# A change to a kernel

A Trainium2 kernel in raw Bass. Each change is traced through the code before it is run; then its result is given, and at the end why.

## The inputs

From the reference program:

~~~python
kernel_name = 'mk_decoder_postln_d2_seqx_r4_6eb10c'
~~~

The reference program's inputs, by name, type and shape:

~~~text
x: float32 [8, 256, 256]
ctx_1024: float32 [8, 256, 256]
fside_BxSxS2_0: float32 [8, 256, 256]
mask_BxS2_bf1: bool [8, 256]
mask_BxSxS2_ik1: int32 [8, 256, 256]
L0_attn_W: float32 [768, 256]
L0_attn_b: float32 [768]
L0_xattn_Wq: float32 [256, 256]
L0_xattn_Wk: float32 [256, 256]
L0_xattn_Wv: float32 [256, 256]
L0_xattn_Wo: float32 [256, 256]
L0_xattn_bo: float32 [256]
L0_xattn_g1: float32 [256]
L0_xattn_b1: float32 [256]
L0_xattn_g2: float32 [256]
L0_xattn_b2: float32 [256]
L0_ffn_n1_w: float32 [256]
L0_ffn_n2_w: float32 [256]
L0_ffn_wq: float32 [256, 256]
L0_ffn_wk: float32 [256, 256]
L0_ffn_wv: float32 [256, 256]
L0_ffn_wo: float32 [256, 256]
L0_ffn_qn_w: float32 [16]
L0_ffn_kn_w: float32 [16]
L0_ffn_gate_w: float32 [4, 256]
L0_ffn_e0_up: float32 [512, 256]
L0_ffn_e0_down: float32 [256, 512]
L0_ffn_e1_w1: float32 [512, 256]
L0_ffn_e1_w2: float32 [512, 256]
L0_ffn_e1_down: float32 [256, 512]
L0_ffn_e2_l1: float32 [512, 256]
L0_ffn_e2_l2: float32 [512, 512]
L0_ffn_e2_l3: float32 [512, 512]
L0_ffn_e2_l4: float32 [256, 512]
L0_ffn_e3_down: float32 [256, 256]
L0_ffn_e3_up: float32 [512, 256]
L0_ffn_e3_out: float32 [256, 512]
L1_attn_ln_w: float32 [256]
L1_attn_ln_b: float32 [256]
L1_attn_Wq: float32 [256, 256]
L1_attn_bq: float32 [256]
L1_attn_Wk: float32 [256, 256]
L1_attn_bk: float32 [256]
L1_attn_Wv: float32 [256, 256]
L1_attn_bv: float32 [256]
L1_attn_Wo: float32 [256, 256]
L1_attn_bo: float32 [256]
L1_xattn_wq_k: float32 [256, 256]
L1_xattn_wq_b: float32 [256]
L1_xattn_wk_k: float32 [256, 256]
L1_xattn_wk_b: float32 [256]
L1_xattn_wv_k: float32 [256, 256]
L1_xattn_wv_b: float32 [256]
L1_xattn_wo_k: float32 [256, 256]
L1_xattn_wo_b: float32 [256]
L1_ffn_wg: float32 [256, 8]
L1_ffn_w1: float32 [8, 256, 1024]
L1_ffn_b1: float32 [8, 1024]
L1_ffn_w2: float32 [8, 1024, 256]
L1_ffn_b2: float32 [8, 256]
~~~

## The kernel

This version passes the check below. Parts that the changes do not touch are left out, as marked.

~~~python
from contextlib import ExitStack
import numpy as np
import concourse.bass as bass
from concourse import mybir
F32 = mybir.dt.float32
BF16 = mybir.dt.bfloat16
I32 = mybir.dt.int32
U32 = mybir.dt.uint32
U8 = mybir.dt.uint8
ALU = mybir.AluOpType
ACT = mybir.ActivationFunctionType
AX = mybir.AxisListType
P = 128
B, S, C = 8, 256, 256
H, D = 16, 16
CC = C // P
TT = S // P
PAIRS = H // 2
LAYERS = 5
STREAMS = 2
HID = 512
E1, DFF, CAP = 8, 1024, int(1.25 * B * S / 8)
KEEP = 192
SKIP = C - KEEP
Q_PARTS = (0, 0, 1, 1, 0, 2)
K_PARTS = (0, 1, 0, 1, 2, 0)
ROWS = 16 * len(Q_PARTS)
SHIFT = 3
LOW = -1.0e30
CAUSAL = (0, 2)
SELF_LN = (1, 2, 3)
class Signal:
    def __init__(self, name, sem, known, step=1):
        self.name, self.sem, self.known, self.step, self.count = name, sem, known, step, 0
    def __call__(self, *label):
        self.count += self.step
        assert self.known["pass"] or not label or (self.name, label) not in self.known, label
        self.known[self.name, label] = self.count
        return self.sem, self.step
    def at(self, *label):
        assert not self.known["pass"] or (self.name, label) in self.known, (self.name, label)
        return self.sem, self.known.get((self.name, label), self.step)
def build(nc, t, known):
    outer = ExitStack()
    with outer:
        x5_dram = nc.dram_tensor("x5_rows", [B * S, C], F32, kind="Internal").ap()
        slots_dram = nc.dram_tensor("slot_rows", [E1 * CAP, C], F32, kind="Internal").ap()
        expert_dram = nc.dram_tensor("expert_rows", [E1 * CAP, C], F32, kind="Internal").ap()
        with ExitStack() as ctx:
            attention_layers(nc, ctx, t, known, x5_dram)
        with ExitStack() as ctx:
            routed_mixture(nc, ctx, t, known, x5_dram, slots_dram, expert_dram)
PARTS, SHIFTED, EXP = PAIRS, PAIRS + 1, PAIRS + 2
OVER = 3
def schedule():
    def between(s, l, at=OVER):
        n = l + 1
        if l == 0:
            steps = [["y"], ["y1"], ["w"], ["k"], ["stat"], ["norm"], [], ["T"], ["q"], ["v"], ["split"]]
        elif l == 1:
            steps = [["y"], ["y1"], ["yT"], ["w"], ["stat"], ["norm"], [], ["T"], ["q", "k"], ["again"], ["inverse", "v"],
                     ["spread", "split"]]
        elif l == 2:
            steps = [["y"], ["y1"], ["yT"], ["w"], ["stat"], ["norm"], ["Tf", "gate"], ["e0", "route"], ["e3a"], ["down"]]
        elif l == 3:
            steps = [["y"], ["y1"], ["yT"], ["w"], ["stat"], ["norm"], [], ["T"], ["k", "q"], ["v"], ["split"]]
        else:
            steps = [["y"], ["y1"], ["yT"], ["w"], ["stat"], ["norm"], [], ["out"]]
        layer = {"T": n, "q": n, "k": n, "v": n, "again": n, "inverse": n, "spread": n, "split": n}
        named = {"y1": ("y", s, l, 1), "Tf": ("T", s, "f", 0)}
        return {at + i: [named.get(x, (x, s, layer.get(x, l), 0)) for x in xs] for i, xs in enumerate(steps)}
    def begin(s, at=0):
        return {at: [("context", s, 0, 0), ("T", s, 0, 0)], at + 1: [("q", s, 0, 0)],
                PARTS: [("k", s, 0, 0)], SHIFTED: [("v", s, 0, 0), ("split", s, 0, 0)]}
    def after_experts(s, at=0):
        steps = [[("stat", s, "f", 0)], [("norm", s, "f", 0)], []] + [[(x, s, 3, 0)] for x in
                                                                      ("T", "q", "k", "v", "again", "split")]
        return {at + i: xs for i, xs in enumerate(steps)}
    def attend(s, l, other, before=None, last=True):
        for p in range(PAIRS):
            yield ("max", s, l, p)
            if before and p < OVER:
                yield ("exp", *before, PAIRS - OVER + p)
                yield ("mix", *before, PAIRS - OVER + p - 2)
                if p == OVER - 1:
                    yield ("mix", *before, PAIRS - 2)
                    yield ("mix", *before, PAIRS - 1)
            yield from other.get(p, ())
        yield ("parts", s, l, 0)
        yield from other.get(PARTS, ())
        yield ("shift", s, l, 0)
        yield from other.get(SHIFTED, ())
        for p in range(PAIRS if last else PAIRS - OVER):
            yield ("exp", s, l, p)
            if p >= 2:
                yield ("mix", s, l, p - 2)
            yield from other.get(EXP + p, ())
        if last:
            yield ("mix", s, l, PAIRS - 2)
            yield ("mix", s, l, PAIRS - 1)
    def experts(s, other, names):
        places = PLACES[len(names)]
        for n, (name, e) in enumerate(names):
            yield (name, s, 2, e)
            for k in places[n]:
                yield from other.get(k, ())
    FIRST = [("e2a", 0), ("e3b", 0), ("e2b", 0), ("down", 3), ("e2c", 0), ("e1a", 0), ("down", 2), ("e1b", 0),
             ("down", 1)]
    SECOND = [("e0", 0), ("e2a", 0), ("e3a", 0), ("down", 0), ("e2b", 0), ("e3b", 0), ("e2c", 0), ("down", 3),
              ("e1a", 0), ("down", 2), ("e1b", 0), ("down", 1)]
    PLACES = {9: [[0, 1], [2], [3], [4, 5], [6, 7], [], [], [], []],
              12: [[0], [1], [3], [4], [5], [6, 7], [8], [], [], [], [], []]}
    order = []
    for steps in begin(0).values():
        order += steps
    order += attend(0, 0, begin(1), last=False)
    order += attend(1, 0, between(0, 0), before=(0, 0), last=False)
    for l in (1, 2):
        order += attend(0, l, between(1, l - 1), before=(1, l - 1), last=False)
        order += attend(1, l, between(0, l), before=(0, l), last=l == 2)
    kept = {k: [x for x in v if x[0] not in ("e0", "e3a", "down")] for k, v in between(1, 2, 0).items()}
    order += experts(0, kept, FIRST)
    order += experts(1, after_experts(0), SECOND)
    order += attend(0, 3, after_experts(1), last=False)
    order += attend(1, 3, between(0, 3), before=(0, 3), last=False)
    order += attend(0, 4, between(1, 3), before=(1, 3), last=False)
    order += attend(1, 4, between(0, 4), before=(0, 4))
    for _, steps in sorted(between(1, 4).items()):
        order += steps
    return order
def attention_layers(nc, ctx, t, known, x5_dram):
    def sb(name, shape, dt=F32):
        return ctx.enter_context(nc.sbuf_tensor(name, shape, dt))
    work = []
    def signal(name, step=1):
        sem = ctx.enter_context(nc.semaphore(name))
        work.append(sem)
        return Signal(name, sem, known, step)
    ident = sb("ident", [P, P])
    ident_b = sb("ident_b", [P, P], BF16)
    causal_q = sb("causal_q", [P, P], BF16)
    causal_k = sb("causal_k", [P, P], BF16)
    rope_swap = sb("rope_swap", [P, P])
    head_sum = sb("head_sum", [P, H // CC])
    head_spread = sb("head_spread", [2 * H, 2 * CC, P])
    rope_cos = sb("rope_cos", [P, S])
    rope_sin = sb("rope_sin", [P, S])
    ones_row = sb("ones_row", [1, P], BF16)
    sum_cols = sb("sum_cols", [P, 32])
    neg_half = sb("neg_half", [P, 2, TT])
    eps_col = sb("eps_col", [P, 1])
    cols = sb("cols", [P, 32])
    rows = sb("rows", [P, 6, C])
    proj = sb("proj", [P, 19, CC, C])
# ... lines 155 to 162 left out
    downs = sb("downs", [P, 4, 4, KEEP])
    gate = sb("gate", [P, CC, 4])
    prefer = sb("prefer", [P, TT, 4])
    X = [sb(f"x{s}", [P, TT, C]) for s in range(STREAMS)]
    HB = [sb(f"h{s}", [P, TT, C]) for s in range(STREAMS)]
    HT = [sb(f"hT{s}", [P, CC, S]) for s in range(STREAMS)]
    T = [sb(f"t{s}", [P, TT, C]) for s in range(STREAMS)]
    QK = [sb(f"qk{s}", [P, 2, CC, S]) for s in range(STREAMS)]
    SP = sb("split", [P, 6, CC * S], BF16)
    QKS = [sb(f"stack{s}", [ROWS + SHIFT, H // 2, 2, 2, S], BF16) for s in range(STREAMS)]
    V = [sb(f"v{s}", [P, TT, H, 32]) for s in range(STREAMS)]
    GP = [sb(f"gp{s}", [P, TT, S]) for s in range(STREAMS)]
    NQ = [sb(f"nq{s}", [P, TT, S], BF16) for s in range(STREAMS)]
    NK = [sb(f"nk{s}", [P, TT, S], BF16) for s in range(STREAMS)]
    PR = sb("probs", [P, 5, 2, TT, S])
    HIDDEN = [PR[:, k, :, :, :].rearrange("p a b c -> p (a b) c") for k in range(5)]
# ... lines 179 to 182 left out
    ST = [sb(f"st{s}", [P, TT, 6]) for s in range(STREAMS)]
    MV = [sb(f"mv{s}", [P, TT, 2]) for s in range(STREAMS)]
    VE = [sb(f"ve{s}", [P, 2, TT]) for s in range(STREAMS)]
    RSTD = [sb(f"rstd{s}", [P, 2, TT]) for s in range(STREAMS)]
    MX = [sb(f"mx{s}", [P, H, TT]) for s in range(STREAMS)]
    MB = [sb(f"max_parts{s}", [P, TT, 2, SHIFT, H // 2], BF16) for s in range(STREAMS)]
    MT = [sb(f"mT{s}", [SHIFT * H, S], BF16) for s in range(STREAMS)]
    RS = [sb(f"rs{s}", [P, TT, H]) for s in range(STREAMS)]
    NR = [sb(f"nr{s}", [P, TT, 2 * H]) for s in range(STREAMS)]
    NT = [sb(f"nT{s}", [2 * H, S]) for s in range(STREAMS)]
    GT = [sb(f"gt{s}", [P, 10, TT, 4]) for s in range(STREAMS)]
    GM = [sb(f"gmx{s}", [P, 6, TT]) for s in range(STREAMS)]
    SLOT = [ctx.enter_context(nc.psum_tensor(f"slot{i}", [P, TT, S], F32)) for i in range(4)]
    BANK = [ctx.enter_context(nc.psum_tensor(f"bank{i}", [P, 2, S], F32)) for i in range(4)]
# ... lines 197 to 199 left out
    act_read = signal("act_read")
    dve_read = signal("dve_read")
    exped = signal("exped")
    maxed = signal("maxed")
# ... lines 204 to 215 left out
    consts_in = ctx.enter_context(nc.semaphore("consts_in"))
    weights_in = [ctx.enter_context(nc.semaphore(f"weights_in{l}")) for l in range(LAYERS + 1)]
    arrived = ctx.enter_context(nc.semaphore("arrived"))
    rounds_ended = ctx.enter_context(nc.semaphore("rounds_ended"))
    released = ctx.enter_context(nc.semaphore("released"))
    COL = {n: i for i, n in enumerate(
        ["g1", "b1", "g2", "b2", "n1", "n2", "lw", "lb", "bqA", "bkA", "bqD", "bkD", "bqE", "bkE", "qn"])}
    GAIN = {1: ("g1", "b1"), 2: ("n1", None), 3: ("lw", "lb"), "f": ("n2", None)}
    QB = {0: "bqA", 3: "bqD", 4: "bqE"}
    KB = {0: "bkA", 3: "bkD", 4: "bkE"}
    def col(name, c=0):
        i = 2 * COL[name] + c
        return cols[:, i:i + 1]
    VROW = {0: 0, 3: 2, 4: 4}
    OROW = {1: 1, 3: 3, 4: 5}
# ... lines 231 to 237 left out
    CONSTS = [(ident, "ident"), (rope_swap, "rope_swap"), (head_sum, "head_sum"), (head_spread, "head_spread"), (rope_cos, "rope_cos"),
              (rope_sin, "rope_sin"), (cols, "cols"), (rows, "rows"), (gate, "gate"), (prefer, "prefer")]
    EXPERTS = [(up0, "up0"), (l1, "l1"), (l2, "l2"), (downs, "downs"), (down3, "down3"), (l3, "l3"), (up3, "up3"),
# ... lines 241 to 258 left out
        def _(pool):
            pool.memset(neg_half[:, :, :], -0.5)
            pool.memset(eps_col[:, :], eps_f)
            pool.memset(sum_cols[:, 0:D], 0.0)
            pool.memset(sum_cols[:, D:32], 1.0)
        @block.vector
        def _(dve):
            for s in range(STREAMS):
                dve.memset(QKS[s][ROWS:ROWS + SHIFT, :, 1, :, :], 1.0)
            dve.memset(ones_row[:, :], 1.0)
            dve.wait_ge(consts_in, 16 * (len(CONSTS) + 2))
            dve.tensor_copy(ident_b[:, :], ident[:, :])
            dve.tensor_copy(causal_q[:, :], X[0][:, 0, 0:P])
            dve.tensor_copy(causal_k[:, :], X[0][:, 1, 0:P])
            for name in ("bqA", "bqD", "bqE", "qn"):
                at = cols[:, 2 * COL[name]:2 * COL[name] + (1 if name == "qn" else 2)]
                dve.tensor_scalar(at, at, 0.25, None, ALU.mult)
    block = ctx.enter_context(nc.Block())
    ROUNDS = B // STREAMS
    SCHEDULE = schedule()
    def finish(eng, i):
        eng.drain()
        eng.sem_inc(arrived, 1)
        eng.wait_ge(released, i + 1)
    def bank_of(*label):
        return BANK[known.get(("bank", label), 0)]
    def slot_of(*label):
        return SLOT[known.get(("slot", label), 0)]
    def mixing(s, l, p):
        return mixed.at(s, l, p) if p % 2 == 0 else bank_filled.at("o", s, l, p // 2)
    READER = {"T": act_read, "TC": act_read, "q": act_read, "k": act_read, "neg": act_read, "sums": act_read, "inverse": act_read, "q2": dve_read, "k2": dve_read, "o": act_read,
# ... lines 290 to 292 left out
    def reader(label):
        kind, s, l = label[:3]
        if kind == "v":
            return dve_read if l in VROW else act_read
        return READER[kind]
    @block.tensor
    def _(pe):
# ... lines 300 to 302 left out
        def bank(*label):
            at = turns["bank"] % 4
            turns["bank"] += 1
            if last_in_bank[at] is not None:
                pe.wait_ge(*reader(last_in_bank[at]).at(*last_in_bank[at]))
            last_in_bank[at] = label
            known["bank", label] = at
            return BANK[at]
        def slot(phase, *label):
            k = turns["slot"] % len(SLOT)
            turns["slot"] += 1
            if last_in_slot[k] is not None:
                was, lab = last_in_slot[k]
                pe.wait_ge(*(maxed if was == "max" else exped).at(*lab))
            last_in_slot[k] = (phase, label)
            known["slot", (phase, *label)] = k
            return SLOT[k]
        def transposes(label, src):
            ps = bank(*label)
            for c in range(CC):
                for tt in range(TT):
                    mm = pe.transpose(ps[:, c, tt * P:(tt + 1) * P], src[:, tt, c * P:(c + 1) * P], ident[:, :])
            mm.then_inc(*bank_filled(*label))
        def turn(s, l):
            if l == 0:
                pe.wait_ge(*x_in[s].at())
                transposes(("T", s, l), X[s])
                return
            pe.wait_ge(*dve_step.at("h", s, l))
            transposes(("T", s, l), X[s] if l == 4 else HB[s])
        def turn_context(s):
            pe.wait_ge(*dve_step.at("hc", s))
            transposes(("TC", s, 0), HB[s])
        def source(s, l):
            if l == 1:
                pe.wait_ge(*act_read.at("TC", s, 0))
                return GP[s]
            if l == 4:
                pe.wait_ge(*ctx_in[s].at(4))
                return T[s]
            return HT[s]
        def project(kind, s, l, w, src):
            ps = bank(kind, s, l)
            for co in range(CC):
                for ci in range(CC):
                    mm = pe.matmul(ps[:, co, :], proj[:, w, ci, co * P:(co + 1) * P], src[:, ci, :],
                                   start=ci == 0, stop=ci == CC - 1)
            mm.then_inc(*bank_filled(kind, s, l))
        def project_rows(kind, s, l, w, src):
            ps = bank(kind, s, l)
            for tt in range(TT):
                for ci in range(CC):
                    mm = pe.matmul(ps[:, tt, :], src[:, ci, tt * P:(tt + 1) * P], proj[:, w, ci, :],
                                   start=ci == 0, stop=ci == CC - 1)
            mm.then_inc(*bank_filled(kind, s, l))
        def rotary_partners(s, l):
            for n, kind in enumerate(("q", "k")):
                pe.wait_ge(*act_read.at(kind, s, l))
                ps = bank(kind + "2", s, l)
                pe.matmul(ps[:, :, :], rope_swap[:, :], QK[s][:, n, :, :], start=True, stop=True)\
                    .then_inc(*bank_filled(kind + "2", s, l))
        def head_sums(s):
            ps = bank("sums", s, 2)
            pe.wait_ge(*act_step.at("sqk", s))
            for tt in range(TT):
                for n in range(2):
                    for c in range(CC):
                        at = (n * CC + c) * (H // CC)
                        mm = pe.matmul(ps[:, tt, at:at + H // CC], (HB, T)[n][s][:, c, tt * P:(tt + 1) * P],
                                       head_sum[:, :], start=True, stop=True)
            mm.then_inc(*bank_filled("sums", s, 2))
        def turn_inverses(s):
            ps = bank("inverse", s, 2)
            pe.wait_ge(*dve_step.at("inverse", s))
            for tt in range(TT):
                mm = pe.transpose(ps[0:2 * H, 0, tt * P:(tt + 1) * P], NR[s][:, tt, :], ident[:, :])
            mm.then_inc(*bank_filled("inverse", s, 2))
        def spread_inverses(s):
            pe.wait_ge(*act_read.at("inverse", s, 2))
            for n, kind in enumerate(("q", "k")):
                ps = bank(kind + "2", s, 2)
                for c in range(CC):
                    mm = pe.matmul(ps[:, c, :], head_spread[:, n * CC + c, :], NT[s][:, :], start=True, stop=True)
                mm.then_inc(*bank_filled(kind + "2", s, 2))
# ... lines 387 to 406 left out
        def turn_maxima(s, l):
            ps = bank("neg", s, l)
            out = ps[:, 0, :].bitcast(BF16)
            pe.wait_ge(*dve_step.at("parts", s, l))
            for qt in range(TT):
                mm = pe.transpose(out[0:SHIFT * H, qt * P:(qt + 1) * P],
                                  MB[s][:, qt, :, :, :].rearrange("p a b c -> p (a b c)"), ident_b[:, :])
            mm.then_inc(*bank_filled("neg", s, l))
        def scores_for_exp(s, l, p):
            if p == 0:
                pe.wait_ge(*shift_in[s].at(l, 1))
            for h in (2 * p, 2 * p + 1):
                ps = slot("exp", s, l, h)
                for kt in range(TT):
# ... lines 421 to 427 left out
                    elif l == 4:
                        mm = pe.matmul(ps[:, kt, :], ident_b[:, :], NK[s][:, kt, :], start=False, stop=True)
                mm.then_inc(*slot_filled("exp", s, l, h))
        def mix_values(s, l, p):
            if p == 0:
# ... lines 433 to 459 left out
        def turn_outputs(s, l, qt):
            if qt == 0:
                pe.wait_ge(*act_read.at("o", s, l, PAIRS // 2 - 1))
            O = QK[s][:, :, :, :].rearrange("p a b c -> p (a b) c")
            ps = bank("y", s, l, qt)
            for g in range(4):
                mm = pe.transpose(ps[:, g // 2, (g % 2) * P:(g % 2 + 1) * P], O[:, g, qt * P:(qt + 1) * P],
                                  ident[:, :])
            mm.then_inc(*bank_filled("y", s, l, qt))
        def expert(kind, s, w, src, kc, halves=2):
            for half in range(halves):
                ps = bank(kind, s, 2, half)
                for j in range(2):
                    o = (2 * half + j) * P
                    for k in range(kc):
                        mm = pe.matmul(ps[:, j, :], w[:, k, o:o + P], src[:, k, :], start=k == 0, stop=k == kc - 1)
                mm.then_inc(*bank_filled(kind, s, 2, half))
        def expert_down(s, e, src):
            ps = bank("down", s, 2, e)
            for tt in range(TT):
                for k in range(4):
                    mm = pe.matmul(ps[:, tt, 0:KEEP], src[:, k, tt * P:(tt + 1) * P], downs[:, e, k, :],
                                   start=k == 0, stop=k == 3)
            mm.then_inc(*bank_filled("down", s, 2, e))
        with pe.Fori(0, ROUNDS) as i:
            for step, s, l, n in SCHEDULE:
# ... lines 486 to 515 left out
                elif step == "yT":
                    pe.wait_ge(*dve_read.at("y", s, l, TT - 1))
                    transposes(("yT", s, l), HB[s])
                elif step == "w" and l > 0:
                    pe.wait_ge(*act_read.at("yT", s, l))
                    project_rows("w", s, l, wo(l), HT[s])
                elif step == "gate":
# ... lines 523 to 525 left out
                    for tt in range(TT):
                        for ci in range(CC):
                            mm = pe.matmul(ps[:, tt, 0:4], HT[s][:, ci, tt * P:(tt + 1) * P], gate[:, ci, :],
                                           start=ci == 0, stop=ci == CC - 1)
                    mm.then_inc(*bank_filled("gate", s, 2))
                elif step == "e0":
                    expert("e0", s, up0, HT[s], 2)
# ... lines 533 to 542 left out
                elif step == "e3b":
                    pe.wait_ge(*act_read.at("e3a", s, 2, 0))
                    expert("e3b", s, up3, HIDDEN[4], 2)
                elif step == "e1a":
# ... lines 547 to 556 left out
    def _(act):
        free = {k: None for k in range(5)}
        def take(k, reader_is_through):
            if free[k] is not None:
                act.wait_ge(*free[k])
            free[k] = reader_is_through
        def read_turned(kind, s, l, dst, names):
            act.wait_ge(*bank_filled.at(kind, s, l))
            ps = bank_of(kind, s, l)
            if names is None:
                act.activation(dst[:, :, :], ps[:, :, :], ACT.Copy).then_inc(*act_read(kind, s, l))
                return
            gain, bias = names
            for c in range(CC):
                a = act.activation(dst[:, c, :], ps[:, c, :], ACT.Identity, scale=col(gain, c),
                                   bias=col(bias, c) if bias else 0.0)
            a.then_inc(*act_read(kind, s, l))
# ... lines 574 to 597 left out
        def exponentials(s, l, p):
            take(p % 3, mixing(s, l, p))
            for a in range(2):
                h = 2 * p + a
                act.wait_ge(*slot_filled.at("exp", s, l, h))
                ps = slot_of("exp", s, l, h)
                dst = PR[:, p % 3, a, :, :]
# ... lines 605 to 612 left out
        def hidden(kind, s, k, func, through, halves=2):
            take(k, through)
            for half in range(halves):
                act.wait_ge(*bank_filled.at(kind, s, 2, half))
                act.activation(HIDDEN[k][:, 2 * half:2 * half + 2, :], bank_of(kind, s, 2, half)[:, :, :], func)\
                   .then_inc(*act_read(kind, s, 2, half))
        with act.Fori(0, ROUNDS) as i:
            for step, s, l, n in SCHEDULE:
# ... lines 621 to 632 left out
                elif step == "again" and l == 2:
                    act.wait_ge(*bank_filled.at("sums", s, l))
                    act.activation(NR[s][:, :, :], bank_of("sums", s, l)[:, :, 0:2 * H], ACT.Sqrt, bias=eps_col[:, :],
                                   scale=1.0 / D).then_inc(*act_read("sums", s, l))
                elif step == "inverse":
                    act.wait_ge(*bank_filled.at("inverse", s, l))
                    act.activation(NT[s][:, :], bank_of("inverse", s, l)[0:2 * H, 0, :], ACT.Copy)\
                       .then_inc(*act_read("inverse", s, l))
                elif step == "shift":
                    act.wait_ge(*bank_filled.at("neg", s, l))
                    src = bank_of("neg", s, l)[:, 0, :].bitcast(BF16)[0:SHIFT * H, 0:S]
                    act.activation(MT[s][:, :], src, ACT.Copy).then_inc(*act_read("neg", s, l))
                elif step == "exp":
                    exponentials(s, l, n)
                elif step == "mix" and n % 2 == 1:
                    act.wait_ge(*bank_filled.at("o", s, l, n // 2))
                    O = QK[s][:, :, :, :].rearrange("p a b c -> p (a b) c")
                    act.activation(O[:, n // 2, :], bank_of("o", s, l, n // 2)[:, 0, :], ACT.Copy).then_inc(*act_read("o", s, l, n // 2))
                elif step == "yT":
                    read_turned("yT", s, l, HT[s], None)
                elif step == "route":
                    act.wait_ge(*dve_step.at("gate_sub", s))
                    act.activation(GT[s][:, 1, :, :], GT[s][:, 0, :, :], ACT.Exp).then_inc(*act_step("gate_exp", s))
                elif step == "e0":
                    hidden("e0", s, 3, ACT.Gelu, bank_filled.at("down", s, 2, 0))
                elif step == "e2a":
                    hidden("e2a", s, 0, ACT.Gelu, bank_filled.at("e2b", s, 2, 1))
                elif step == "e2b":
                    hidden("e2b", s, 1, ACT.Gelu, bank_filled.at("e2c", s, 2, 1))
                elif step == "e2c":
                    hidden("e2c", s, 0, ACT.Gelu, bank_filled.at("down", s, 2, 2))
                elif step == "e3a":
                    hidden("e3a", s, 4, ACT.Gelu, bank_filled.at("e3b", s, 2, 1), 1)
                elif step == "e3b":
                    hidden("e3b", s, 2, ACT.Gelu, bank_filled.at("down", s, 2, 3))
                elif step == "e1a":
                    hidden("e1a", s, 3, ACT.Silu, bank_filled.at("down", s, 2, 1))
            finish(act, i)
    @block.vector
    def _(dve):
        def then(ins):
            ins.then_inc(*dve_chain())
            dve.wait_ge(dve_chain.sem, dve_chain.count)
        def later(ins):
            ins.then_inc(*dve_chain())
            return dve_chain.count
        def read(count):
            dve.wait_ge(dve_chain.sem, count)
        def statistics(s, src, label, mean_square):
            for tt in range(TT):
                a = dve.bn_stats(ST[s][:, tt, :], src[:, tt, :])
            then(a)
            for tt in range(TT):
                a = dve.bn_aggr(MV[s][:, tt, :], ST[s][:, tt, :])
            if mean_square:
                then(a)
                then(dve.tensor_tensor(VE[s][:, 0, :], MV[s][:, :, 0], MV[s][:, :, 0], ALU.mult))
                a = dve.tensor_tensor(MV[s][:, :, 1], VE[s][:, 0, :], MV[s][:, :, 1], ALU.add)
            a.then_inc(*dve_step("stat", *label))
        def centred(s, src, dst, which):
            for tt in range(TT):
                a = dve.tensor_scalar(dst[:, tt, :], src[:, tt, :], MV[s][:, tt, 0:1], RSTD[s][:, which, tt:tt + 1],
                                      ALU.subtract, ALU.mult)
            return a
        def normalise(s, l, after):
            dve.wait_ge(*pool_step.at("rstd", s, l))
            if after in SELF_LN:
                centred(s, T[s], HB[s], 1).then_inc(*dve_step("h", s, after))
                centred(s, T[s], X[s], 0).then_inc(*dve_step("x", s, after))
            else:
                centred(s, T[s], X[s], 0).then_inc(*dve_step("h", s, after))
        def read_values(s, l):
            dve.wait_ge(*bank_filled.at("v", s, l))
            ps = bank_of("v", s, l)
            dve.wait_ge(*pool_step.at("v_zeros" if l == 4 else "v_ones", s))
            for tt in range(TT):
                a = dve.tensor_tensor(V[s][:, tt, :, 0:D], ps[:, tt, :].rearrange("p (h d) -> p h d", d=D),
                                      rows[:, VROW[l], :].rearrange("p (h d) -> p h d", d=D), ALU.add)
            a.then_inc(*dve_read("v", s, l))
        def partners(s, l):
            for n, kind in enumerate(("q", "k")):
                dve.wait_ge(*bank_filled.at(kind + "2", s, l))
                sin = rope_sin[:, :].unsqueeze(1).to_broadcast([P, CC, S])
                dve.tensor_tensor((HB, T)[n][s][:, :, :], bank_of(kind + "2", s, l)[:, :, :], sin, ALU.mult)\
                   .then_inc(*dve_read(kind + "2", s, l))
        def rotate(s, l):
            done = []
            for n, kind in enumerate(("q", "k")):
                dve.wait_ge(*dve_read.at(kind + "2", s, l))
                dve.wait_ge(*pool_step.at("cos" + kind, s, l))
                done.append(later(dve.tensor_tensor(QK[s][:, n, :, :], QK[s][:, n, :, :], (HB, T)[n][s][:, :, :],
                                                    ALU.add)))
            return done
        def normalise_heads(s, l):
            for n, kind in enumerate(("q", "k")):
                dve.wait_ge(*bank_filled.at(kind + "2", s, l))
                dve.wait_ge(*act_read.at(kind, s, l))
                dve.tensor_tensor(QK[s][:, n, :, :], QK[s][:, n, :, :], bank_of(kind + "2", s, l)[:, :, :], ALU.mult)\
                   .then_inc(*dve_read(kind + "2", s, l))
        def split(s, l):
            full = [QK[s][:, n, :, :].rearrange("p a b -> p (a b)") for n in range(2)]
            part = [[SP[:, 3 * n + j, :] for j in range(3)] for n in range(2)]
            whole = l in (2, 3)
            if not whole:
                for kind in "qk":
                    dve.wait_ge(*act_read.at(kind, s, l))
            else:
                done = rotate(s, l) if l == 3 else None
                for n in range(2):
                    if l == 3:
                        read(done[n])
                    else:
                        dve.wait_ge(*dve_read.at("qk"[n] + "2", s, l))
                first = []
                for n in range(2):
                    first.append( later(dve.tensor_copy(part[n][0], full[n])))
            rest = []
            for n in range(2):
                if whole:
                    read(first[n])
                rest.append(later(dve.tensor_tensor(full[n], full[n], part[n][0], ALU.subtract)))
            second = []
            for n in range(2):
                read(rest[n])
                second.append(later(dve.tensor_copy(part[n][1], full[n])))
            for n in range(2):
                read(second[n])
                a = dve.tensor_tensor(part[n][2], full[n], part[n][1], ALU.subtract)
            a.then_inc(*dve_step("split", s, l))
        def maximum(s, l, p):
            for h in (2 * p, 2 * p + 1):
                dve.wait_ge(*slot_filled.at("max", s, l, h))
                ps = slot_of("max", s, l, h)
                if l in CAUSAL:
                    for qt in range(TT):
                        a = dve.tensor_reduce(MX[s][:, h, qt:qt + 1], ps[:, qt, 0:(qt + 1) * P], AX.X, ALU.max)
                else:
                    a = dve.tensor_reduce(MX[s][:, h, :], ps[:, :, :], AX.X, ALU.max)
                a.then_inc(*maxed(s, l, h))
        def maxima_parts(s, l):
            m = MX[s][:, :, :].rearrange("p (h a) q -> p q a h", a=2)
            dve.wait_ge(*maxed.at(s, l, H - 1))
            then(dve.tensor_scalar(MB[s][:, :, :, 0, :], m, -1.0, None, ALU.mult))
            then(dve.tensor_tensor(m, m, MB[s][:, :, :, 0, :], ALU.add))
            then(dve.tensor_scalar(MB[s][:, :, :, 1, :], m, -1.0, None, ALU.mult))
            then(dve.tensor_tensor(m, m, MB[s][:, :, :, 1, :], ALU.add))
            dve.tensor_scalar(MB[s][:, :, :, 2, :], m, -1.0, None, ALU.mult).then_inc(*dve_step("parts", s, l))
        def outputs(s, l, qt):
            dve.wait_ge(*bank_filled.at("y", s, l, qt))
            ps = bank_of("y", s, l, qt)[:, :, :].rearrange("p a (b e) -> p (a b) e", e=32)
            then(dve.reciprocal(RS[s][:, qt, :].unsqueeze(2), ps[:, :, D:D + 1]))
            dst = HB[s][:, qt, :].rearrange("p (h d) -> p h d", d=D)
            dve.tensor_tensor(dst, ps[:, :, 0:D], RS[s][:, qt, :].unsqueeze(2).to_broadcast([P, H, D]), ALU.mult)\
               .then_inc(*dve_read("y", s, l, qt))
        def residual(s, l):
            t_, x_ = T[s][:, :, :], X[s][:, :, :]
            if l == 0:
                dve.wait_ge(*dve_read.at("y", s, l, TT - 1))
                then(dve.tensor_tensor(t_, x_, HB[s][:, :, :], ALU.add))
                return
            dve.wait_ge(*bank_filled.at("w", s, l))
            ps = bank_of("w", s, l)
            if l == 2:
                dve.tensor_copy(T[s][:, :, 0:SKIP], X[s][:, :, 0:SKIP])
                dve.tensor_tensor(T[s][:, :, SKIP:C], ps[:, :, SKIP:C], X[s][:, :, SKIP:C], ALU.add)\
                   .then_inc(*dve_read("w", s, l))
            else:
                dve.wait_ge(*pool_step.at("xb", s, l))
                dve.tensor_tensor(t_, ps[:, :, :], x_, ALU.add).then_inc(*dve_read("w", s, l))
            dve.wait_ge(*dve_read.at("w", s, l))
        def routing(s):
            g = lambda k: GT[s][:, k, :, :]
            m = lambda k: GM[s][:, k, :]
            wide = lambda k: GM[s][:, k, :].unsqueeze(2).to_broadcast([P, TT, 4])
            dve.wait_ge(*dve_read.at("gate", s, 2))
            then(dve.tensor_tensor(g(3), g(2), wide(0), ALU.is_equal))
            then(dve.tensor_tensor(g(3), g(3), prefer[:, :, :], ALU.mult))
# ... lines 810 to 828 left out
        def read_gate(s):
            dve.wait_ge(*bank_filled.at("gate", s, 2))
            dve.tensor_scalar(GT[s][:, 2, :, :], bank_of("gate", s, 2)[:, :, 0:4], 3.4028235e38, -3.4028235e38,
                              ALU.min, ALU.max).then_inc(*dve_read("gate", s, 2))
            dve.wait_ge(*dve_read.at("gate", s, 2))
            then(dve.tensor_reduce(GM[s][:, 0, :], GT[s][:, 2, :, :], AX.X, ALU.max))
            dve.tensor_tensor(GT[s][:, 0, :, :], GT[s][:, 2, :, :],
                              GM[s][:, 0, :].unsqueeze(2).to_broadcast([P, TT, 4]), ALU.subtract)\
               .then_inc(*dve_step("gate_sub", s))
        def add_expert(s, e):
            dve.wait_ge(*bank_filled.at("down", s, 2, e))
            ps = bank_of("down", s, 2, e)
            for tt in range(TT):
                acc = T[s][:, tt, SKIP:C]
                a = dve.scalar_tensor_tensor(out=acc, in0=ps[:, tt, 0:KEEP], scalar=GT[s][:, 9, tt, e:e + 1], in1=acc,
                                             op0=ALU.mult, op1=ALU.add)
            a.then_inc(*dve_read("down", s, 2, e))
            dve.wait_ge(*dve_read.at("down", s, 2, e))
        with dve.Fori(0, ROUNDS) as i:
            for step, s, l, n in SCHEDULE:
                if step == "context":
                    dve.wait_ge(*ctx_in[s].at(0))
                    statistics(s, HB[s], (s, "c"), False)
                    dve.wait_ge(*pool_step.at("rstd", s, "c"))
                    centred(s, HB[s], HB[s], 0).then_inc(*dve_step("hc", s))
                elif step == "v" and l in VROW:
                    read_values(s, l)
                elif step == "again" and l == 2:
                    dve.wait_ge(*act_read.at("sums", s, l))
                    dve.reciprocal(NR[s][:, :, :], NR[s][:, :, :]).then_inc(*dve_step("inverse", s))
                elif step == "spread":
                    normalise_heads(s, l)
                elif step == "again" and l == 3:
# ... lines 862 to 868 left out
                elif step == "exp" and l == 4:
# ... lines 870 to 873 left out
                    elif s == 1:
                        dve.wait_ge(*mixing(0, l, PAIRS - 2 + n))
                    dve.tensor_tensor(PR[:, 3 + n % 2, 0, :, :], PR[:, n % 3, 0, :, :], GP[s][:, :, :], ALU.mult)\
                       .then_inc(*dve_step("weighted", s, n))
# ... lines 878 to 896 left out
                elif step == "e1b":
                    for half in range(2):
# ... lines 899 to 901 left out
                        dve.tensor_tensor(hid, bank_of("e1b", s, 2, half)[:, :, :], hid, ALU.mult)\
                           .then_inc(*dve_read("e1b", s, 2, half))
                elif step == "down":
                    add_expert(s, n)
            finish(dve, i)
    @block.gpsimd
    def _(pool):
        def then(ins):
            ins.then_inc(*pool_chain())
            pool.wait_ge(pool_chain.sem, pool_chain.count)
        def inverse_roots(s, l, eps, again=None):
            pool.wait_ge(*dve_step.at("stat", s, l))
            a = pool.tensor_scalar(VE[s][:, 0, :], MV[s][:, :, 1], eps, None, ALU.add)
            n = 1
            if again is not None:
                a = pool.tensor_scalar(VE[s][:, 1, :], MV[s][:, :, 1], 1.0 + again, eps * again, ALU.mult, ALU.add)
                n = 2
            then(a)
            pool.tensor_tensor(RSTD[s][:, 0:n, :], VE[s][:, 0:n, :], neg_half[:, 0:n, :], ALU.pow)\
                .then_inc(*pool_step("rstd", s, l))
        with pool.Fori(0, ROUNDS) as i:
            for s in range(STREAMS):
                pool.memset(V[s][:, :, :, D:32], 1.0).then_inc(*pool_step("v_ones", s))
            for step, s, l, n in SCHEDULE:
                if step == "context":
# ... lines 927 to 934 left out
                    pool.wait_ge(*pool_step.at("m_row", s))
                elif step == "stat":
                    if l == 2:
                        inverse_roots(s, l, eps_f)
                    else:
                        inverse_roots(s, l, eps_n, {0: eps_n, 1: eps_f, "f": eps_n}.get(l))
                elif step == "q" and l == 4:
                    pool.wait_ge(*mixing(s, 3, PAIRS - 1))
                    pool.memset(V[s][:, :, :, D:32], 0.0).then_inc(*pool_step("v_zeros", s))
                elif step == "again" and l == 3:
                    for k, kind in enumerate(("q", "k")):
                        pool.wait_ge(*bank_filled.at(kind + "2", s, l))
                        qk = QK[s][:, k, :, :]
                        pool.tensor_tensor(qk, qk, rope_cos[:, :].unsqueeze(1).to_broadcast([P, CC, S]), ALU.mult)\
                            .then_inc(*pool_step("cos" + kind, s, l))
                elif step == "exp" and l == 4:
                    pool.wait_ge(*exped.at(s, l, 2 * n + 1))
                    pool.wait_ge(*group_in[s].at())
                    if n >= 2:
                        pool.wait_ge(*mixing(s, l, n - 2))
                    elif s == 1:
                        pool.wait_ge(*mixing(0, l, PAIRS - 2 + n))
                    pool.tensor_tensor(PR[:, 3 + n % 2, 1, :, :], PR[:, n % 3, 1, :, :], GP[s][:, :, :], ALU.mult)\
                        .then_inc(*pool_step("weighted", s, n))
                elif step == "split" and l in OROW:
                    pool.wait_ge(*dve_step.at("h" if l == 4 else "x", s, l))
                    pool.wait_ge(*bank_filled.at("T", s, l))
                    x_ = X[s][:, :, :]
# ... lines 963 to 968 left out
    def _(sp):
        flat = "b p t c -> (b p) t c"
        def stack(s, l):
            sp.wait_ge(*dve_step.at("split", s, l))
            for j, (a, b) in enumerate(zip(Q_PARTS, K_PARTS)):
                sp.dma_start(QKS[s][D * j:D * (j + 1), :, :, :, :], SP[:, a:3 + b + 1:3 + b - a, :])\
                    .then_inc(*stack_in[s](l, j))
        with sp.Fori(0, ROUNDS) as i:
            for s in range(STREAMS):
                at = bass.ds(2 * i + s, 1)
                sp.dma_start(HB[s][:, :, :], t["ctx"][at].rearrange(flat)).then_inc(*ctx_in[s](0))
                sp.dma_start(X[s][:, :, :], t["x"][at].rearrange(flat)).then_inc(*x_in[s]())
                sp.dma_start(QK[s][:, 0, :, :].bitcast(I32), t["mask"][at].rearrange(flat)).then_inc(*mask_in[s]("q"))
                sp.dma_start(QK[s][:, 1, :, :].bitcast(I32), t["maskT"][at].rearrange(flat)).then_inc(*mask_in[s]("k"))
                sp.dma_start(m_u8[s][:, :], t["m_cols"][at].rearrange("b p t -> (b p) t")).then_inc(*mask_in[s]("c"))
                sp.dma_start(mr_u8[s][:, :], t["m_rows"][at].rearrange("b o t -> (b o) t"))\
                    .then_inc(*mask_in[s]("all"))
            for step, s, l, n in SCHEDULE:
                at = bass.ds(2 * i + s, 1)
                if step == "split":
                    stack(s, l)
                elif step == "shift":
                    sp.wait_ge(*act_read.at("neg", s, l))
                    for a in range(2):
                        rows_of = MT[s][a * SHIFT * PAIRS:(a + 1) * SHIFT * PAIRS, :]
                        sp.dma_start(QKS[s][ROWS:ROWS + SHIFT, :, 0, a, :], rows_of).then_inc(*shift_in[s](l, a))
                elif step == "T" and l == 2:
                    sp.wait_ge(*bank_filled.at("v", s, 1))
                    sp.dma_start(GP[s][:, :, :], t["gpT"][at].rearrange(flat)).then_inc(*group_in[s]())
                elif step == "T" and l == 4:
                    sp.wait_ge(*dve_step.at("h", s, 4))
                    sp.dma_start(T[s][:, :, :], t["ctxT"][at].rearrange(flat)).then_inc(*ctx_in[s](4))
                elif step == "out":
                    sp.wait_ge(*dve_step.at("h", s, LAYERS))
                    rows_out = x5_dram.rearrange("(b t p) c -> b p t c", t=TT, p=P)[at]
                    sp.dma_start(rows_out.rearrange(flat), X[s][:, :, :]).then_inc(*x_out(s))
            sp.wait_ge(*x_out.at(1))
            sp.wait_ge(arrived, 4 * i + 4)
            sp.sem_inc(rounds_ended, 1)
            for sem in work:
                sp.sem_clear(sem)
            sp.sem_inc(released, 1)
def routed_mixture(nc, ctx, t, known, x5_dram, slots_dram, expert_dram):
    def sb(name, shape, dt=F32):
        return ctx.enter_context(nc.sbuf_tensor(name, shape, dt))
    def signal(name, step=1):
        return Signal(name, ctx.enter_context(nc.semaphore(name)), known, step)
    G = B * S // P
    SLOTS = E1 * CAP
    ST = SLOTS // P
    CH = [(0, P), (P, P), (2 * P, CAP - 2 * P)]
    FC = DFF // P
    x5 = sb("x5", [P, G, C])
    xt = sb("xt", [P, 2, CC, P])
    ident = sb("ident2", [P, P])
    upto = sb("upto", [P, P])
    upto_b = sb("upto_b", [P, P], BF16)
# ... lines 1026 to 1049 left out
    BANK = [ctx.enter_context(nc.psum_tensor(f"pbank{i}", [P, 512], F32)) for i in range(8)]
# ... lines 1051 to 1076 left out
    UPS = [BANK[k] for k in range(2, 5)]
    DOWNS = [BANK[k] for k in range(5, 8)]
    @block.sync
    def _(sp):
# ... lines 1081 to 1085 left out
        def weights(e):
            if e >= 2:
                sp.wait_ge(*pe_down.at(e - 2, 2))
            sp.dma_start(w1[e % 2][:, :, :], t["w1"][e]).then_inc(*w_in[e % 2](e, 1))
            sp.dma_start(w2[e % 2][:, :, :], t["w2"][e]).then_inc(*w_in[e % 2](e, 2))
# ... lines 1091 to 1096 left out
        for e in range(E1):
            for j, (c0, m) in enumerate(CH):
                sp.wait_ge(*dve_down.at(e, j))
                sp.dma_start(expert_dram[e * CAP + c0:e * CAP + c0 + m, :], eo[0:m, j, :])\
# ... lines 1101 to 1107 left out
    def logits(pe, g):
        pe.wait_ge(*act_turned.at(g))
        for ci in range(CC):
            mm = pe.matmul(BANK[2][:, g * E1:(g + 1) * E1], xt[:, g % 2, ci, :], wg[:, ci, :],
                           start=ci == 0, stop=ci == CC - 1)
        mm.then_inc(*pe_logits(g))
    @block.tensor
    def _(pe):
# ... lines 1116 to 1128 left out
        pe.matmul(BANK[3][:, 0:P], upto_b[:, :], flat, start=True, stop=True)
        pe.matmul(BANK[4][:, 0:P], ones_b[:, :], flat, start=True, stop=True).then_inc(*pe_counts("all"))
        for n in range(ST // 2):
            pe.wait_ge(*slots_in[(2 * n) // 5].at("in"))
# ... lines 1133 to 1184 left out
    def _(dve):
        def then(ins):
            ins.then_inc(*dve_chain())
            dve.wait_ge(dve_chain.sem, dve_chain.count)
        def wide(k):
            return red[:, k, :].unsqueeze(2).to_broadcast([P, G, E1])
        L = lambda k: lg[:, k, :, :]
        R = lambda k: red[:, k, :]
# ... lines 1193 to 1200 left out
        then(dve.tensor_reduce(R(0), L(2), AX.X, ALU.max))
        dve.tensor_tensor(L(0), L(2), wide(0), ALU.subtract).then_inc(*dve_done("sub"))
        then(dve.tensor_tensor(L(3), L(2), wide(0), ALU.is_equal))
        then(dve.tensor_tensor(L(3), L(3), prefer[:, :, :], ALU.mult))
# ... lines 1205 to 1253 left out
    def _(pool):
# ... lines 1255 to 1259 left out
        for g in range(G):
            pool.indirect_dma_start(slots_dram, bass.IndirectOffsetOnAxis(ap=idx[:, g:g + 1], axis=0), x5[:, g, :],
                                    None, bounds_check=SLOTS - 1, oob_is_err=False).then_inc(*scattered(g))
        for j in range(3):
            pool.wait_ge(*expert_out[j].at(E1 - 1))
        pool.wait_ge(*dve_done.at("back"))
        for g in range(G):
            pool.indirect_dma_start(back[:, g, :], None, expert_dram,
                                    bass.IndirectOffsetOnAxis(ap=idx[:, g:g + 1], axis=0),
                                    bounds_check=SLOTS - 1, oob_is_err=False).then_inc(*gathered(g))
        pool.wait_ge(*dve_done.at("stats"))
        a = pool.tensor_scalar(ve[:, :], mv[:, :, 1], 1e-5, None, ALU.add)
# ... lines 1272 to 1277 left out
    order = np.array([(hh * 2 + c) * D + d for c in range(CC) for d in range(D) for hh in range(H // CC)])
# ... lines 1279 to 1337 left out
def program(nc, arrays, known):
    t = {}
    for name, v in arrays.items():
        t[name] = nc.dram_tensor(f"in_{name}", v.shape, mybir.dt.from_np(v.dtype), kind="ExternalInput").ap()
    t["out"] = nc.dram_tensor("out_x", [B * S, C], F32, kind="ExternalOutput").ap()
    for name in ("x", "ctx", "ctxT"):
        t[name] = t[name].rearrange("b (t p) c -> b p t c", p=P)
    build(nc, t, known)
    return nc
def kernel(**inputs):
    import concourse.bacc as bacc
    from concourse.bass_utils import run_bass_kernel_spmd
    arrays = layouts(inputs)
    known = {"pass": False}
    program(bacc.Bacc("TRN2", target_bir_lowering=False, num_devices=1), arrays, known)
    known["pass"] = True
    nc = program(bacc.Bacc("TRN2", target_bir_lowering=False, num_devices=1), arrays, known)
    r = run_bass_kernel_spmd(nc, [{f"in_{k}": v for k, v in arrays.items()}], core_ids=[0])
    return r.results[0]["out_x"].reshape(B, S, C)
~~~

## The check

Each version is built for the chip and then run in the instruction-level simulator with its race detector on. The run must end, and the outputs must be finite and agree with the reference within bounds. A version can fail by a data race, a semaphore race, a deadlock, NaN or inf, wrong values, a read of memory that it has not written, or a refusal by the build. The simulator fills memory that was never written with NaN and refuses most reads of bytes that still belong to an earlier tile.

## Change 1, to the kernel above

~~~diff
--- before.py
+++ after.py
@@ -51,19 +51,18 @@
         with ExitStack() as ctx:
             routed_mixture(nc, ctx, t, known, x5_dram, slots_dram, expert_dram)
 PARTS, SHIFTED, EXP = PAIRS, PAIRS + 1, PAIRS + 2
-OVER = 3
 def schedule():
-    def between(s, l, at=OVER):
+    def between(s, l, at=0):
         n = l + 1
         if l == 0:
-            steps = [["y"], ["y1"], ["w"], ["k"], ["stat"], ["norm"], [], ["T"], ["q"], ["v"], ["split"]]
+            steps = [["y"], ["y1"], ["w"], ["k"], ["stat"], ["norm"], [], [], [], ["T", "q"], ["split"]]
         elif l == 1:
-            steps = [["y"], ["y1"], ["yT"], ["w"], ["stat"], ["norm"], [], ["T"], ["q", "k"], ["again"], ["inverse", "v"],
-                     ["spread", "split"]]
+            steps = [["y"], ["y1"], ["yT"], ["w"], ["stat"], ["norm"], [], [], [], ["T", "q"], ["k"], ["again"],
+                     ["inverse"], ["spread", "split"]]
         elif l == 2:
-            steps = [["y"], ["y1"], ["yT"], ["w"], ["stat"], ["norm"], ["Tf", "gate"], ["e0", "route"], ["e3a"], ["down"]]
+            steps = [["y"], ["y1"], ["yT"], ["w"], ["stat"], ["norm"], ["Tf"], [], [], ["gate", "e0", "route"], ["e3a"], ["down"]]
         elif l == 3:
-            steps = [["y"], ["y1"], ["yT"], ["w"], ["stat"], ["norm"], [], ["T"], ["k", "q"], ["v"], ["split"]]
+            steps = [["y"], ["y1"], ["yT"], ["w"], ["stat"], ["norm"], ["k"], [], [], ["T", "q"], ["split"]]
         else:
             steps = [["y"], ["y1"], ["yT"], ["w"], ["stat"], ["norm"], [], ["out"]]
         layer = {"T": n, "q": n, "k": n, "v": n, "again": n, "inverse": n, "spread": n, "split": n}
@@ -71,33 +70,27 @@
         return {at + i: [named.get(x, (x, s, layer.get(x, l), 0)) for x in xs] for i, xs in enumerate(steps)}
     def begin(s, at=0):
         return {at: [("context", s, 0, 0), ("T", s, 0, 0)], at + 1: [("q", s, 0, 0)],
-                PARTS: [("k", s, 0, 0)], SHIFTED: [("v", s, 0, 0), ("split", s, 0, 0)]}
+                SHIFTED: [("k", s, 0, 0), ("split", s, 0, 0)]}
     def after_experts(s, at=0):
         steps = [[("stat", s, "f", 0)], [("norm", s, "f", 0)], []] + [[(x, s, 3, 0)] for x in
-                                                                      ("T", "q", "k", "v", "again", "split")]
+                                                                      ("T", "q", "k", "again", "split")]
         return {at + i: xs for i, xs in enumerate(steps)}
-    def attend(s, l, other, before=None, last=True):
+    def attend(s, l, other):
         for p in range(PAIRS):
             yield ("max", s, l, p)
-            if before and p < OVER:
-                yield ("exp", *before, PAIRS - OVER + p)
-                yield ("mix", *before, PAIRS - OVER + p - 2)
-                if p == OVER - 1:
-                    yield ("mix", *before, PAIRS - 2)
-                    yield ("mix", *before, PAIRS - 1)
             yield from other.get(p, ())
         yield ("parts", s, l, 0)
         yield from other.get(PARTS, ())
         yield ("shift", s, l, 0)
+        yield ("v", s, l, 0)
         yield from other.get(SHIFTED, ())
-        for p in range(PAIRS if last else PAIRS - OVER):
+        for p in range(PAIRS):
             yield ("exp", s, l, p)
             if p >= 2:
                 yield ("mix", s, l, p - 2)
             yield from other.get(EXP + p, ())
-        if last:
-            yield ("mix", s, l, PAIRS - 2)
-            yield ("mix", s, l, PAIRS - 1)
+        yield ("mix", s, l, PAIRS - 2)
+        yield ("mix", s, l, PAIRS - 1)
     def experts(s, other, names):
         places = PLACES[len(names)]
         for n, (name, e) in enumerate(names):
@@ -113,18 +106,18 @@
     order = []
     for steps in begin(0).values():
         order += steps
-    order += attend(0, 0, begin(1), last=False)
-    order += attend(1, 0, between(0, 0), before=(0, 0), last=False)
+    order += attend(0, 0, begin(1))
+    order += attend(1, 0, between(0, 0))
     for l in (1, 2):
-        order += attend(0, l, between(1, l - 1), before=(1, l - 1), last=False)
-        order += attend(1, l, between(0, l), before=(0, l), last=l == 2)
+        order += attend(0, l, between(1, l - 1))
+        order += attend(1, l, between(0, l))
     kept = {k: [x for x in v if x[0] not in ("e0", "e3a", "down")] for k, v in between(1, 2, 0).items()}
     order += experts(0, kept, FIRST)
     order += experts(1, after_experts(0), SECOND)
-    order += attend(0, 3, after_experts(1), last=False)
-    order += attend(1, 3, between(0, 3), before=(0, 3), last=False)
-    order += attend(0, 4, between(1, 3), before=(1, 3), last=False)
-    order += attend(1, 4, between(0, 4), before=(0, 4))
+    order += attend(0, 3, after_experts(1))
+    order += attend(1, 3, between(0, 3))
+    order += attend(0, 4, between(1, 3))
+    order += attend(1, 4, between(0, 4))
     for _, steps in sorted(between(1, 4).items()):
         order += steps
     return order
@@ -733,30 +726,18 @@
             full = [QK[s][:, n, :, :].rearrange("p a b -> p (a b)") for n in range(2)]
             part = [[SP[:, 3 * n + j, :] for j in range(3)] for n in range(2)]
             whole = l in (2, 3)
-            if not whole:
-                for kind in "qk":
-                    dve.wait_ge(*act_read.at(kind, s, l))
-            else:
-                done = rotate(s, l) if l == 3 else None
-                for n in range(2):
+            done = rotate(s, l) if l == 3 else None
+            for n, kind in enumerate("qk"):
+                if whole:
                     if l == 3:
                         read(done[n])
                     else:
-                        dve.wait_ge(*dve_read.at("qk"[n] + "2", s, l))
-                first = []
-                for n in range(2):
-                    first.append( later(dve.tensor_copy(part[n][0], full[n])))
-            rest = []
-            for n in range(2):
-                if whole:
-                    read(first[n])
-                rest.append(later(dve.tensor_tensor(full[n], full[n], part[n][0], ALU.subtract)))
-            second = []
-            for n in range(2):
-                read(rest[n])
-                second.append(later(dve.tensor_copy(part[n][1], full[n])))
-            for n in range(2):
-                read(second[n])
+                        dve.wait_ge(*dve_read.at(kind + "2", s, l))
+                    then(dve.tensor_copy(part[n][0], full[n]))
+                else:
+                    dve.wait_ge(*act_read.at(kind, s, l))
+                then(dve.tensor_tensor(full[n], full[n], part[n][0], ALU.subtract))
+                then(dve.tensor_copy(part[n][1], full[n]))
                 a = dve.tensor_tensor(part[n][2], full[n], part[n][1], ALU.subtract)
             a.then_inc(*dve_step("split", s, l))
         def maximum(s, l, p):
~~~

### Trace

1. Hunks in order.
 - `OVER = 3` goes, and `between` defaults to `at=0`.
 - The step lists of `between` for l = 0 to 3 are re-spaced. "v" is removed from them, "T"/"q" move to index 9, l==2 puts "gate", "e0" and "route" at index 9, and l==3 puts "k" at index 6.
 - `begin` emits "k" and "split" at SHIFTED. `after_experts` loses "v".
 - `attend` loses `before` and `last`, runs all eight exps itself, and yields "v" of its own stream after "shift".
 - The `order` calls follow. `experts`, FIRST, SECOND and PLACES are untouched.
 - `split` on VectorE processes q and then k, with `then` chains. It touches QK[s], SP and dve_chain.

2. Index arithmetic. PAIRS is 8, so PARTS = 8, SHIFTED = 9 and EXP = 10. `attend` emits `other` at keys 0 to 7, 8, 9 and 10 to 17. The longest list, l==1, has indices 0 to 13 ("spread","split" at 13 = EXP+3). The l==2 list ends at 11, and l==0 and l==3 end at 10. Inside `attend` every key is emitted, so no step is lost there.

3. `split`. For q, `then(tensor_copy(part0))` is followed by `then(subtract)`, `then(copy part1)` and a final subtract; k follows. Does the last increment cover q's last subtract? `a.then_inc(*dve_step("split", s, l))` is on k's final subtract. The vector queue is strict FIFO, and several `then` waits on later k instructions lie between the two subtracts. For l==3, `done = rotate(s, l)` still precedes `read(done[n])`. For non-whole layers `act_read.at(kind, s, l)` is waited per kind before that kind is read. The data chain is intact.

4. "v" moved into `attend(s, l)`. Are its inputs still alive? For l=1 the source is GP[s]. SP overwrites GP at "T" with l==2, after `sp.wait_ge(*bank_filled.at("v", s, 1))`; v(s,1) is in attend(s,1), while T(s,2) is in between(s,1), which comes later. For l=0, 2 and 3, HT[s] is rewritten by "yT" or a later "T", and both fall after this attend. For l=4, T[s] is written by `residual` only after attend(s,4). V[s] is needed first by mix 0, which is emitted after exp 2. Ordering holds. The PE dispatch of "v" is partly left out and is not judged.

5. The expert stage does not use `attend`. Which keys does it emit? `kept` is built from `between(1, 2, 0)`. The indices for l==2 are now y 0, y1 1, yT 2, w 3, stat 4, norm 5, Tf 6, empty 7, empty 8, then gate/e0/route 9, e3a 10, down 11. The filter drops e0, e3a and down, so index 9 keeps ("gate",1,2,0) and ("route",1,2,0).

 FIRST has 9 entries, and PLACES[9] is `[[0, 1], [2], [3], [4, 5], [6, 7], [], [], [], []]`. Run by hand: e2a emits 0 and 1, e3b 2, e2b 3, down3 4 and 5, e2c... stands at n=4 and emits 6 and 7; the last four emit nothing. Key 9 is never asked for: `yield from other.get(k, ())` takes only those k. Before the change "gate" was at 6 and "route" at 7, both covered.

 So gate(1) and route(1) are absent from SCHEDULE on every engine.

6. Does another call emit them? attend(1,2,between(0,2)) emits gate and route of stream 0 at SHIFTED. The only other between(1, ...) calls are with l = 0, 1, 3 and 4. SECOND holds e0, e2a, ... and down for stream 1, with no gate or route. Nothing else supplies them.

7. Does the build notice? `Signal.at` asserts that a waited label is known in the second pass. The waits on gate labels are in `read_gate`, in `routing` and in ACT's "route" branch, all driven by the missing steps. The PE bank wait uses labels that were really allocated. No printed line waits for a missing label, so no assertion follows.

8. Consumer. In SECOND, ("down",0) for s=1 runs `add_expert(1, 0)`: `scalar=GT[s][:, 9, tt, e:e + 1]`. Who writes GT[1]? The printed writers are `read_gate` (planes 2 and 0), ACT route (plane 1) and `routing` (plane 3, the rest left out). They follow gate or route, and neither step exists for stream 1. `add_expert` still passes its wait, because `bank_filled.at("down", s, 2, e)` depends only on PE matmuls from HIDDEN. VectorE thus reads GT[1] plane 9 in round 0 while it was never written, so it holds the NaN fill. The result goes into T[1], then "stat" and "norm" for "f", and X[1].

9. SECOND's other places. `after_experts` now has keys 0 to 7 (stat 0, norm 1, empty 2, T 3, q 4, k 5, again 6, split 7). PLACES[12] names 0, 1, 3, 4, 5, 6, 7 and 8; all are covered, and 8 is simply empty.

10. "k" for layer 4 at index 6, in attend(1,3,between(0,3)). The order is max 6, k(0,4), max 7, parts, shift(1,3), v(1,3), T(0,4), q(0,4). `source(s, 4)` on PE has `pe.wait_ge(*ctx_in[s].at(4))`. SP issues that DMA only at `step == "T" and l == 4`, which is after its own "shift" for (1,3), where it has `sp.wait_ge(*act_read.at("neg", s, l))`. That needs `turn_maxima(1, 3)` on PE, behind k(0,4). If "k" at l=4 goes through `source`, as the ctxT load suggests (the dispatch is left out), PE and SP wait on each other for ever. Previously "T" preceded "k" and SP had no such shift in between. This comes in layer 3, later than step 8.

11. e0(0), gate(0) and route(0) at SHIFTED of attend(1,2): hidden uses PR[3], and e3a at EXP+0 uses PR[4]. The exponentials of layer 2 use `p % 3`, so buffers 0 to 2. No overlap arises.

12. Weighing. The certain fault is that stream 1's gate and route steps fall out of the schedule, so `add_expert(1, 0)` reads GT[1] plane 9 before any write, in round 0 at layer 2. The likely circular wait around k(0,4) comes later in the same round, and would be the report only if the NaN read does not stop the run. The forecast is a read of never-written memory, with NaN as its visible form.

Verdict before the run: it reads memory that it has not written, or goes out of bounds (chance of passing: 2 in 100).

### Result

The version read memory that it had not written, or went out of bounds.

~~~text
RuntimeError: Attempt to read data for sbuf tensor gt1 (id: 84) accessed memory that's uninitialized
~~~

## Trying a fix

Steps 5 to 8 found it: `gt1` is GT[1], read unwritten because PLACES[9] never requests key 9, where gate and route now stand. The repair requests 9 after 6 and 7. The likely wait cycle of step 10 goes too: SP loads ctxT at norm(s,3), before "k".

~~~diff
--- before.py
+++ after.py
@@ -102,5 +102,5 @@
     SECOND = [("e0", 0), ("e2a", 0), ("e3a", 0), ("down", 0), ("e2b", 0), ("e3b", 0), ("e2c", 0), ("down", 3),
               ("e1a", 0), ("down", 2), ("e1b", 0), ("down", 1)]
-    PLACES = {9: [[0, 1], [2], [3], [4, 5], [6, 7], [], [], [], []],
+    PLACES = {9: [[0, 1], [2], [3], [4, 5], [6, 7, 9], [], [], [], []],
               12: [[0], [1], [3], [4], [5], [6, 7], [8], [], [], [], [], []]}
     order = []
@@ -977,5 +977,5 @@
                     sp.wait_ge(*bank_filled.at("v", s, 1))
                     sp.dma_start(GP[s][:, :, :], t["gpT"][at].rearrange(flat)).then_inc(*group_in[s]())
-                elif step == "T" and l == 4:
+                elif step == "norm" and l == 3:
                     sp.wait_ge(*dve_step.at("h", s, 4))
                     sp.dma_start(T[s][:, :, :], t["ctxT"][at].rearrange(flat)).then_inc(*ctx_in[s](4))
~~~

Key 9 restores the order Tf, gate, route for stream 1 before SECOND, so GT[1] plane 9 is written ahead of `add_expert(1, 0)`. The ctxT load keeps its wait on h(s,4) and its count, and SP reaches it before the next shift, so k(s,4) can be served. The remaining risk lies in left-out waits tied to the moved "v" and "k" steps, such as reuse of SP or V; the printed orders speak for a pass. Chance of passing: 80 in 100.

The patched version passed the check.

The run confirms a pass with both hunks in place; neither was tested alone, and the patched version was not run on a chip. Requesting key 9 cures the fault: it brings back the dropped steps with the waits they already had. That `routing` fills plane 9, and that "k" waits for ctxT, are guesses at left-out lines. The SP hunk gives up the load's place at "T"; moving "k" behind "T" should, by the printed order, avoid the same cycle (not run), at the cost of that part of the change.

## Why change 1 failed

The rule is the code's own: `yield from other.get(k, ())` emits only the keys that a place names, so a filled key that no place names is dropped for all engines at once. Before the change the l==2 list had "gate" at 6 and "route" at 7, and `[6, 7]` asked for both.

A chip would be harmed (not run): by the code, stream 1's gate weights are never computed, so leftover bytes would scale its experts' outputs.

The trace in hindsight. Steps 5 and 6 decided it, and step 8 follows the loss to its consumer.

Step 12 has one false phrase, "with NaN as its visible form": the error reports the uninitialized read itself, and no NaN is shown.

Step 4 leaves the PE dispatch of "v" open. Step 10 rests on a left-out dispatch of "k"; its circular wait likely exists, but the failing run stopped without showing it. The patched version issues the ctxT load before "k", so its pass leaves the doubt about the failing version open.

To carry over. When steps move to other indices in a hand-made schedule, check that every consumer that selects indices by a fixed list still names each non-empty one, for each stream, since a missing key drops work silently.
